# A change to a kernel

A Trainium2 kernel in raw Bass. Each change is traced through the code before it is run; then its result is given, and at the end why.

## The inputs

From the reference program:

~~~python
kernel_name = 'mk_gnn_preln_d2_gnn_r8_077df8'
~~~

The reference program's inputs, by name, type and shape:

~~~text
x: float32 [6250, 256]
src: int32 [206250]
dst: int32 [206250]
edge_attr_10: float32 [206250, 10]
edge_attr_4: float32 [206250, 4]
edge_weight: float32 [206250]
L0_gnn_w1: float32 [256, 256]
L0_gnn_gamma1: float32 [256]
L0_gnn_beta1: float32 [256]
L0_gnn_w2: float32 [256, 256]
L0_gnn_eps_weight: float32 [1]
L0_gnn_gamma_h: float32 [256]
L0_gnn_beta_h: float32 [256]
L1_gnn_w_00_0: float32 [64, 64]
L1_gnn_w_11_0: float32 [64, 64]
L1_gnn_w_01_1: float32 [64, 64]
L1_gnn_w_10_1: float32 [64, 64]
L1_gnn_fc_w1: float32 [10, 64]
L1_gnn_fc_w2: float32 [64, 1]
~~~

## The kernel

This version passes the check below. Parts that the changes do not touch are left out, as marked.

~~~python
import concourse.bass as bass
from concourse import mybir
from concourse.alu_op_type import AluOpType as ALU
from contextlib import ExitStack
N, E, D, MUL = 6250, 206250, 256, 64
P = 128
J = 4
SB_EDGES = P * J
SLOTS = 4
SB = -(-(-(-E // SB_EDGES)) // SLOTS) * SLOTS
STEPS = SB // SLOTS
W = 32
PAIRS = -(-N // (2 * P))
NPAD = PAIRS * 2 * P
FAR = 8192
CH = 400
NCH = NPAD // CH
LAST = N - (NCH - 1) * CH
EMB, HID = 10, 64
KROUND = 256
EPS = 1e-5
SILU_NORM = 1.679177
NEIGHBOURS = 16.0
DST_TILES = -(-SB // P)
f32, i32, bf16 = mybir.dt.float32, mybir.dt.int32, mybir.dt.bfloat16
ACT = mybir.ActivationFunctionType
AX = mybir.AxisListType
FEATURES = [MUL + 3 * i for i in range(MUL)] + list(range(MUL)) + [MUL + 3 * i + v for v in (1, 2) for i in range(MUL)]
PARTS = ((0, (2, 3)), (1, (0, 1)), (2, (1, 2)), (3, (3, 1)), (0, (0, 1)))
WK_BLOCKS = ((0, 0, 2, "w_10_1"), (0, 1, 3, "w_10_1"), (1, 0, 1, "w_11_0"), (1, 1, 0, "w_01_1"),
             (2, 0, 2, "w_01_1"), (2, 1, 1, "w_11_0"), (3, 0, 1, "w_11_0"), (3, 1, 3, "w_01_1"),
             (4, 0, 0, "w_10_1"), (4, 1, 1, "w_00_0"))
class Memory:
    def __init__(self, nc, ctx):
        def sb(name, shape, dt=f32):
            return ctx.enter_context(nc.sbuf_tensor(name, shape, dt))
        def dram(name, shape):
            return nc.dram_tensor(name, shape, f32).ap()
        self.big = sb("big", [P, 5 * NPAD])
        self.acc = self.big[:, :].rearrange("p (k n) -> p k n", k=5)
        self.agg3 = self.big[:, 0:3 * NPAD].rearrange("p (k n) -> p k n", k=3)
        self.deg = self.agg3[:, 2, :]
        at = [3 * NPAD]
        def part(n):
            at[0] += n
            assert at[0] <= 5 * NPAD
            return self.big[:, at[0] - n:at[0]]
        self.w_edge = part((SB + 1) * J)
        self.attr = part(SB * J * 4).rearrange("p (t j c) -> p t j c", j=J, c=4)
        self.w1T = part(2 * D).rearrange("p (k o) -> p k o", k=2)
        self.w2T = part(2 * D).rearrange("p (k o) -> p k o", k=2)
        self.emb = part(SLOTS * P).rearrange("p (u e) -> p u e", u=SLOTS)
        self.hid = part(2 * 2 * P).rearrange("p (b q e) -> p b q e", b=2, q=2)
# ... lines 54 to 63 stand in the diff
        self.rel = sb("rel", [P, SB + 1, J])
        self.coef = sb("coef", [P, SB + 1, J, 4])
        self.sel = sb("sel", [P, 2, J, 4, W])
        self.stage = self.coef[:, 0:2 * 5 * 2 * P // (4 * J), :, :].rearrange("p (b x) j c -> p b (x j c)", b=2)\
            .rearrange("p b (k n) -> p b k n", k=5)
        def early(k):
            n = SB_EDGES // (4 * J)
            return self.coef[:, n * k:n * (k + 1), :, :].rearrange("p t j c -> p (t j c)")
        tiles = self.coef[:, 0:2 * DST_TILES * SB_EDGES // (4 * J), :, :].rearrange("p t j c -> p (t j c)")
        tiles = tiles.rearrange("p (z k e) -> p z k e", z=2, k=DST_TILES)
        self.dst_f, self.dst_z = tiles[:, 0], tiles[:, 1]
        self.diag_span, self.diag_min = early(2 * DST_TILES), early(2 * DST_TILES + 1)
        self.hT = self.sel[:, :, :, :, :].rearrange("p b j c n -> p b (j c n)")
        self.maskf = sb("maskf", [P, 2, J, W])
        self.maskb = sb("maskb", [P, 2, J, W], bf16)
        self.agg_sb = sb("agg_sb", [P, 2, D + MUL])
        self.base_bc = sb("base_bc", [P, DST_TILES * P])
        self.base_f = sb("base_f", [1, SB])
        self.base_i = sb("base_i", [1, SB], i32)
        self.rounds_i = sb("rounds_i", [1, 1], i32)
        self.iota0 = sb("iota0", [P, W])
        self.iota = sb("iota", [P, W])
        self.wk = sb("wk", [P, 5, D])
        self.fc2 = sb("fc2", [P, 2])
        self.ident = sb("ident", [P, P])
        self.ones = sb("ones", [P, P])
# ... lines 90 to 93 left out
        self.mv = sb("mv", [P, 2, 2])
        self.scale = sb("scale", [P, 2])
        self.shift = sb("shift", [P, 2])
        self.tmp2 = sb("tmp2", [P, 2])
        self.st6 = sb("st6", [P, 2, 2, 6])
        self.tmv = sb("tmv", [P, 2, 2, 2])
        self.rstd = sb("rstd", [P, 2, 2])
        self.nmr = sb("nmr", [P, 2, 2])
        self.std = sb("std", [P, 2, 2])
        self.eps_bn = sb("eps_bn", [P, 1])
        self.colmin = sb("colmin", [P, DST_TILES])
        self.colspan = sb("colspan", [P, DST_TILES])
        self.spanmax = sb("spanmax", [P, 1])
        self.thresh = sb("thresh", [P, KROUND])
        self.rounds_f = sb("rounds_f", [P, 1])
        self.ps = [ctx.enter_context(nc.psum_tensor(f"bank{i}", [P, 512], f32)) for i in range(8)]
        self.g_tab = dram("g_tab", [NPAD, D])
        self.xh_tab = dram("xh_tab", [NPAD, D])
        self.x2_tab = dram("x2_tab", [NPAD, D])
        self.h2_tab = dram("h2_tab", [NPAD, D])
def sems(nc, ctx, *names):
    return [ctx.enter_context(nc.semaphore(n)) for n in names]
def pair_rows(table, i):
# ... lines 117 to 141 stand in the diff
    nc.vector.reciprocal(m.rstd[:, b, :], m.std[:, b, :]).then_inc(chain, 1)
    dve.wait_ge(chain, 2 * i + 2)
    nc.vector.scalar_tensor_tensor(m.nmr[:, b, :], m.tmv[:, b, :, 0], -1.0, m.rstd[:, b, :],
                                   ALU.mult, ALU.mult).then_inc(ready, 1)
def root(nc, m, act, var_ready, std_ready, i, b):
    act.wait_ge(var_ready, i + 1)
    nc.scalar.activation(m.std[:, b, :], m.tmv[:, b, :, 1], ACT.Sqrt, bias=m.eps_bn[:, 0:1]).then_inc(std_ready, 1)
# ... lines 149 to 161 stand in the diff
        hT_bank = [m.ps[b] for b in range(2)]
# ... lines 163 to 169 stand in the diff
        def _(sp):
            def store_g(i, b):
                sp.wait_ge(g_sb, i + 1)
                sp.sem_inc(mark_s, 1)
                sp.dma_start(pair_rows(m.g_tab, i), g_t[:, b]).then_inc(g_out[b], 16)
            def store_xh(i, b):
# ... lines 176 to 192 stand in the diff
                sp.wait_ge(sem[1], 16 * half)
        @block.vector
        def _(dve):
            steps = [0]
            def link(ins):
                steps[0] += 1
                ins.then_inc(tail, 1)
                dve.wait_ge(tail, steps[0])
            def hT_out(i, b, first):
                dve.wait_ge(hT_ready, i + 1)
# ... lines 203 to 267 stand in the diff
                act.sem_inc(mark_a, 1)
# ... lines 269 to 290 stand in the diff
            first_addend(PAIRS - 2, 1)
            first_addend(PAIRS - 1, 0)
        @block.tensor
        def _(pe):
            def transpose_h(i, b, first):
                pe.wait_ge(h_ready, i + 1)
                if not first:
                    pe.wait_ge(hT_sb, i - 1)
                pe.sem_inc(mark_pe, 1)
                for a in range(2):
                    for k in range(2):
                        last = nc.tensor.transpose(hT_bank[b][:, 2 * P * k + P * a:2 * P * k + P * (a + 1)],
                                                   h_t[:, b, a, P * k:P * (k + 1)], m.ident[:, :])
                last.then_inc(hT_ready, 1)
            def multiply(i, b, first):
                pe.wait_ge(hT_sb, i + 1)
                if not first:
                    pe.wait_ge(g_sb, i - 1)
                pe.sem_inc(mark_pe, 1)
                for a in range(2):
                    for k in range(2):
                        last = nc.tensor.matmul(g_bank[b][:, D * a:D * (a + 1)],
                                                m.hT[:, b, 2 * P * k + P * a:2 * P * k + P * (a + 1)],
                                                m.w1T[:, k, :], start=(k == 0), stop=(k == 1))
                last.then_inc(g_ready, 1)
            def transpose_g(i, b, first):
                pe.wait_ge(g_sb, i + 1)
                if not first:
                    pe.wait_ge(addend, i - 1)
                pe.sem_inc(mark_pe, 1)
                for a in range(2):
                    for k in range(2):
# ... lines 323 to 372 stand in the diff
    rounds = eng.value_load(m.rounds_i[0:1, 0:1], min_val=1, max_val=KROUND)
    with eng.Fori(0, rounds) as r:
        with eng.Fori(0, STEPS) as i:
            for u in range(SLOTS):
                body(r * SB + i * SLOTS + u, i * SLOTS + u, u, r * STEPS + i)
def sweep(nc, m, layer, table, idx_rows, emb_rows):
    first = layer == 1
    tag = f"e{layer}_"
    ctx = ExitStack()
    with ctx:
        names = ("idx_landed", "emb_landed", "rows_landed")
        idx_landed, emb_landed, rows_landed = (sems(nc, ctx, *(f"{tag}{n}{u}" for u in range(SLOTS))) for n in names)
        (sel_ready, sums_ready, sums_sb, sumsT_ready, added, hid_ready, hid_sb, rad_ready, rad_sb, chain, mask_ready,
         mark_d, mark_pe, mark_p, mark_s) = sems(nc, ctx, *(tag + n for n in (
             "sel_ready", "sums_ready", "sums_sb", "sumsT_ready", "added", "hid_ready", "hid_sb", "rad_ready",
             "rad_sb", "chain", "mask_ready", "mark_d", "mark_pe", "mark_p", "mark_s")))
        block = ctx.enter_context(nc.Block())
        width = W if first else 4 * W
        sums = [m.ps[b][0:width, 0:D] for b in range(2)]
        sumsT = [m.ps[2 + b][:, 0:3 * W] for b in range(2)]
        hidden = [m.ps[4 + b][:, 0:2 * P] for b in range(2)]
        radial = [m.ps[6 + b][:, 0:J] for b in range(2)]
        sums_out = [(m.agg_sb0 if first else m.agg_sb)[0:width, b, :] for b in range(2)]
        accs = m.agg3 if first else m.acc
        @block.sync
        def _(sp):
            def step(g, t, u, n):
                sp.wait_ge(sums_sb, g + 1)
                sp.sem_inc(mark_s, 1)
                sp.dma_start(m.idx[:, u, :], idx_rows[bass.ds(t, 1), :, :].rearrange("t p j -> p (t j)")).then_inc(idx_landed[u], 16)
                if first:
                    sp.wait_ge(hid_sb, g + 1)
                    sp.sem_inc(mark_s, 1)
                    sp.dma_start(m.emb[0:J * EMB, u, :], emb_rows[bass.ds(t, 1), :, :].rearrange("t k e -> k (t e)")).then_inc(emb_landed[u], 16)
# ... lines 407 to 409 left out
            def step(g, t, u, n):
                pool.wait_ge(idx_landed[u], 16 * n + 16)
                pool.sem_inc(mark_p, 1)
                for j in range(J):
                    pool.indirect_dma_start(out=m.rows[:, u, j, :], out_offset=None, in_=table,
                                            in_offset=bass.IndirectOffsetOnAxis(ap=m.idx[:, u, j:j + 1], axis=0),
                                            bounds_check=N - 1, oob_is_err=False).then_inc(rows_landed[u], 16)
            superblocks(nc, pool, m, step)
        @block.tensor
        def _(pe):
            def step(g, t, u, n):
                b = u % 2
                if first:
# ... lines 423 to 425 left out
                    for q in range(2):
                        last = nc.tensor.matmul(hidden[b][:, P * q:P * (q + 1)], m.fc1[0:J * EMB, P * q:P * (q + 1)],
                                                m.emb[0:J * EMB, u, :], start=True, stop=True)
                    last.then_inc(hid_ready, 1)
                pe.wait_ge(rows_landed[u], 16 * J * (n + 1))
# ... lines 431 to 433 left out
                for j in range(J):
                    sel = m.sel0[:, b, j, :] if first else m.sel[:, b, j, :, :].rearrange("p c n -> p (c n)")
                    last = nc.tensor.matmul(sums[b], sel, m.rows[:, u, j, :], start=(j == 0), stop=(j == J - 1))
                last.then_inc(sums_ready, 1)
                if first:
# ... lines 439 to 441 left out
                    for q in range(2):
                        last = nc.tensor.matmul(radial[b][:, 2 * q:2 * q + 2], m.hid[:, b, q, :], m.fc2[:, :],
                                                start=True, stop=True)
                    last.then_inc(rad_ready, 1)
# ... lines 446 to 453 left out
                if first:
                    for k in range(2):
                        last = nc.tensor.transpose(sumsT[b][:, W * k:W * (k + 1)], sums_out[b][:, P * k:P * (k + 1)],
                                                   m.ident[0:W, 0:W])
                else:
                    for q, (_, (col, _)) in enumerate(PARTS[:4]):
                        last = nc.tensor.transpose(m.ps[2 + b][:, P * q:P * (q + 1)],
                                                   sums_out[b][:, MUL * col:MUL * (col + 2)], m.ident[:, :])
                last.then_inc(sumsT_ready, 1)
            superblocks(nc, pe, m, step)
        @block.scalar
        def _(act):
# ... lines 466 to 468 left out
            def step(g, t, u, n):
                b = u % 2
                if first:
                    act.wait_ge(hid_ready, g + 1)
                    nc.scalar.activation(m.hid[:, b, :, :], hidden[b].rearrange("p (q e) -> p q e", q=2), ACT.Silu,
                                         scale=EMB ** -0.5).then_inc(hid_sb, 1)
                act.wait_ge(sums_ready, g + 1)
                if not first:
                    nc.scalar.activation(sums_out[b][:, D:D + MUL], sums[b][:, MUL:2 * MUL], ACT.Copy)
                nc.scalar.activation(sums_out[b][:, 0:D], sums[b], ACT.Copy).then_inc(sums_sb, 1)
            superblocks(nc, act, m, step)
        @block.vector
        def _(dve):
            dve.sem_inc(added, 2)
            dve.sem_inc(rad_sb, 2)
            def select(t, b, step, masks):
                mask = m.maskb[:, b] if first else m.maskf[:, b]
                rel = m.rel[:, bass.ds(t, 1), :].rearrange("p t j -> p (t j)")
                nc.vector.tensor_tensor(mask, m.iota[:, :].unsqueeze(1).to_broadcast([P, J, W]),
                                        rel.unsqueeze(2).to_broadcast([P, J, W]), ALU.is_equal).then_inc(mask_ready, 1)
                dve.wait_ge(mask_ready, masks + 1)
                if first:
                    w = m.w_edge[:, bass.ds(t * J, J)]
                    nc.vector.tensor_tensor(m.sel0[:, b], mask, w.unsqueeze(2).to_broadcast([P, J, W]),
                                            ALU.mult).then_inc(sel_ready, 1)
                else:
                    c = m.coef[:, bass.ds(t, 1), :, :].rearrange("p t j c -> p (t j) c")
                    nc.vector.tensor_tensor(m.sel[:, b], mask.unsqueeze(2).to_broadcast([P, J, 4, W]),
                                            c.unsqueeze(3).to_broadcast([P, J, 4, W]), ALU.mult).then_inc(sel_ready, 1)
# ... lines 498 to 501 left out
            nc.vector.tensor_copy(m.base_i[:, :], m.base_bc[0:1, 0:SB]).then_inc(chain, 1)
            dve.wait_ge(chain, 1)
            select(0, 0, 0, 0)
            rounds = dve.value_load(m.rounds_i[0:1, 0:1], min_val=1, max_val=KROUND)
            with dve.Fori(0, rounds) as r:
                with dve.Fori(0, STEPS) as i:
                    for u in range(SLOTS):
                        g, t, b = r * SB + i * SLOTS + u, i * SLOTS + u, u % 2
                        base = dve.value_load(m.base_i[0:1, bass.ds(t, 1)], min_val=0, max_val=NPAD - W)
                        select(t + 1, 1 - b, g + 1, g + 1)
                        if first:
                            dve.wait_ge(rad_ready, g + 1)
                            dve.sem_inc(mark_d, 1)
                            nc.vector.tensor_tensor(m.coef[:, bass.ds(t, 1), :, :].rearrange("p t j c -> p (t j) c"),
                                                    m.attr[:, bass.ds(t, 1), :, :].rearrange("p t j c -> p (t j) c"),
                                                    radial[b].unsqueeze(2).to_broadcast([P, J, 4]), ALU.mult).then_inc(rad_sb, 1)
# ... lines 518 to 526 left out
                        nc.vector.tensor_tensor(window, window, new, ALU.add).then_inc(added, 1)
                dve.wait_ge(sel_ready, (r + 1) * SB + 1)
                nc.vector.tensor_scalar_add(m.iota[:, :], m.iota[:, :], float(W))
                nc.vector.tensor_scalar(m.base_f[:, :], m.base_f[:, :], float(W), float(NPAD - W),
                                        ALU.add, ALU.min).then_inc(chain, 1)
                dve.wait_ge(chain, 2 * r + 2)
                nc.vector.tensor_copy(m.base_i[:, :], m.base_f[:, :]).then_inc(chain, 1)
                dve.wait_ge(chain, 2 * r + 3)
def batch_factors(nc, m, dve, chain, at0, var_ready, std_ready, gamma, beta):
    for k in range(2):
        last = nc.vector.bn_aggr(m.mv[:, k, :], m.stats[:, k, :, :].rearrange("p c s -> p (c s)"))
    last.then_inc(var_ready, 1)
    dve.wait_ge(std_ready, 1)
    nc.vector.reciprocal(m.scale[:, :], m.tmp2[:, :]).then_inc(chain, 1)
    dve.wait_ge(chain, at0 + 1)
    nc.vector.tensor_tensor(m.scale[:, :], m.scale[:, :], m.bn_par[:, gamma, :], ALU.mult).then_inc(chain, 1)
    dve.wait_ge(chain, at0 + 2)
    nc.vector.tensor_tensor(m.tmp2[:, :], m.mv[:, :, 0], m.scale[:, :], ALU.mult).then_inc(chain, 1)
    dve.wait_ge(chain, at0 + 3)
    return nc.vector.tensor_tensor(m.shift[:, :], m.bn_par[:, beta, :], m.tmp2[:, :], ALU.subtract)
def second_product(nc, m):
    ctx = ExitStack()
    with ctx:
        (relu_ready, mm_ready, out_sb, stats_done, chain, deg_floor, deg_root, deg_ready, scale_ready, var1, std1,
         var2, std2, mark_d, mark_pe) = sems(nc, ctx, *("p_" + n for n in (
# ... lines 552 to 568 left out
        def _(pe):
            def step(c, b, first, real):
                pe.wait_ge(relu_ready, c + 1)
                if not first:
                    pe.wait_ge(out_sb, c - 1)
                pe.sem_inc(mark_pe, 1)
                for k in range(2):
                    for q in range(2):
                        last = nc.tensor.matmul(banks[b][k], m.w2T[:, q, P * k:P * (k + 1)],
                                                m.agg3[:, q, bass.ds(c * CH, CH)], start=(q == 0), stop=(q == 1))
                last.then_inc(mm_ready, 1)
            chunks(pe, step)
        @block.scalar
        def _(act):
# ... lines 583 to 585 left out
            nc.scalar.activation(m.tmp2[:, :], m.mv[:, :, 1], ACT.Sqrt, bias=m.eps_bn[:, 0:1]).then_inc(std1, 1)
            act.wait_ge(scale_ready, 1)
            def step(c, b, first, real):
                for k in range(2):
                    chunk = m.agg3[:, k, bass.ds(c * CH, CH)]
                    last = nc.scalar.activation(chunk, chunk, ACT.Relu, bias=m.shift[:, k:k + 1], scale=m.scale[:, k:k + 1])
                last.then_inc(relu_ready, 1)
            chunks(act, step)
            act.wait_ge(var2, 1)
            nc.scalar.activation(m.tmp2[:, :], m.mv[:, :, 1], ACT.Sqrt, bias=m.eps_bn[:, 0:1]).then_inc(std2, 1)
        @block.vector
        def _(dve):
            def statistics(c, real):
                for k in range(2):
                    last = nc.vector.bn_stats(m.stats[:, k, bass.ds(c, 1), :].rearrange("p c s -> p (c s)"),
# ... lines 601 to 606 left out
            batch_factors(nc, m, dve, chain, 0, var1, std1, 0, 1).then_inc(scale_ready, 1)
# ... lines 608 to 610 left out
            def step(c, b, first, real):
                dve.wait_ge(mm_ready, c + 1)
                for k in range(2):
                    last = nc.vector.tensor_tensor(m.agg3[:, k, bass.ds(c * CH, CH)], banks[b][k],
                                                   m.deg[:, bass.ds(c * CH, CH)], ALU.mult)
                last.then_inc(out_sb, 1)
                dve.wait_ge(out_sb, c + 1)
                dve.sem_inc(mark_d, 1)
                last = statistics(c, real)
                if at(c, NCH - 1):
                    last.then_inc(stats_done, 1)
# ... lines 622 to 624 left out
def between(nc, m):
    ctx = ExitStack()
    with ctx:
        xh_in = sems(nc, ctx, "b_xh_in0", "b_xh_in1")
        out_s = sems(nc, ctx, "b_out0", "b_out1")
        relu_ready, turned, x2_ready, var_ready, std_ready, factors, h2_ready, chain, mark_pe, mark_a, mark_d, mark_s = sems(
# ... lines 631 to 634 left out
        def _(sp):
            def store(i, b):
                sp.wait_ge(x2_ready, i + 1)
                sp.sem_inc(mark_s, 1)
                sp.dma_start(pair_rows(m.x2_tab, i), x2[:, b]).then_inc(out_s[b], 16)
                sp.wait_ge(h2_ready, i + 1)
                sp.sem_inc(mark_s, 1)
                sp.dma_start(pair_rows(m.h2_tab, i), h2[:, b]).then_inc(out_s[b], 16)
            def step(i, b, s, first):
                if not first:
                    sp.wait_ge(x2_ready, i - 1)
                sp.dma_start(xh[:, b], pair_rows(m.xh_tab, i)).then_inc(xh_in[b], 16)
                if at(i, 1) or not first:
                    store(i - 1, 1 - b)
            node_pairs(sp, step)
            store(PAIRS - 1, 0)
            sp.wait_ge(out_s[0], 32 * (PAIRS // 2 + 1))
            sp.wait_ge(out_s[1], 32 * (PAIRS // 2))
        @block.scalar
        def _(act):
            def step(i, b, s, first):
                if not first:
                    act.wait_ge(turned, i - 1)
                    act.sem_inc(mark_a, 1)
                for k in range(2):
                    last = nc.scalar.activation(relu[:, b, k, :], m.agg3[:, k, bass.ds(i * (2 * P), 2 * P)], ACT.Relu,
                                                bias=m.shift[:, k:k + 1], scale=m.scale[:, k:k + 1])
                last.then_inc(relu_ready, 1)
                if not (first and i == 0):
                    norm(i - 1, 1 - b)
            def norm(i, b):
                root(nc, m, act, var_ready, std_ready, i, b)
                act.wait_ge(factors, i + 1)
                for a in range(2):
                    last = nc.scalar.activation(h2[:, b, a, :], x2[:, b, a, :], ACT.Relu,
                                                bias=m.nmr[:, b, a:a + 1], scale=m.rstd[:, b, a:a + 1])
                last.then_inc(h2_ready, 1)
# ... lines 672 to 674 left out
        def _(pe):
            def step(i, b, s, first):
                pe.wait_ge(relu_ready, i + 1)
                if not first:
                    pe.wait_ge(x2_ready, i - 1)
                pe.sem_inc(mark_pe, 1)
                for a in range(2):
                    for k in range(2):
                        last = nc.tensor.transpose(m.ps[b][:, D * a + P * k:D * a + P * (k + 1)],
                                                   relu[:, b, k, P * a:P * (a + 1)], m.ident[:, :])
                last.then_inc(turned, 1)
            node_pairs(pe, step)
        @block.vector
        def _(dve):
            nc.vector.tensor_copy(m.coef[:, SB, :, :], m.coef[:, 0, :, :])
            def step(i, b, s, first):
                dve.wait_ge(xh_in[b], 16 * s + 16)
                dve.wait_ge(turned, i + 1)
                if not first:
                    dve.wait_ge(h2_ready, i - 1)
                    dve.wait_ge(out_s[b], 32 * s)
                nc.vector.tensor_tensor(x2[:, b], m.ps[b][:, :].rearrange("p (a f) -> p a f", a=2), xh[:, b],
                                        ALU.add).then_inc(x2_ready, 1)
                dve.wait_ge(x2_ready, i + 1)
                moments(nc, m, dve, chain, var_ready, std_ready, factors, mark_d, i, b, x2[:, b],
                        None if first else h2_ready)
# ... lines 701 to 705 left out
def output(nc, m, out):
    ctx = ExitStack()
    with ctx:
        x2_in = sems(nc, ctx, "o_x2_in0", "o_x2_in1")
        out_s = sems(nc, ctx, "o_out0", "o_out1")
        staged, mm_ready, y_ready, mark_a, mark_pe, mark_p = sems(
# ... lines 712 to 715 left out
        def _(sp):
            def step(i, b, s, first):
                if not first:
                    sp.wait_ge(y_ready, i - 1)
                sp.dma_start(m.tile_in[:, b], pair_rows(m.x2_tab, i)).then_inc(x2_in[b], 16)
# ... lines 721 to 723 left out
            def step(i, b, s, first):
                if not first:
                    act.wait_ge(mm_ready, i - 1)
                    act.sem_inc(mark_a, 1)
                nc.scalar.activation(stage[:, b], m.acc[:, :, bass.ds(i * (2 * P), 2 * P)], ACT.Copy).then_inc(staged, 1)
            node_pairs(act, step)
        @block.tensor
        def _(pe):
            def step(i, b, s, first):
                pe.wait_ge(staged, i + 1)
                if not first:
                    pe.wait_ge(y_ready, i - 1)
                pe.sem_inc(mark_pe, 1)
                for a in range(2):
                    for n, (k, c0, c1) in enumerate(((1, 0, P), (0, P, D), (2, MUL, 3 * MUL), (3, MUL, D), (4, 0, P))):
                        last = nc.tensor.matmul(m.ps[b][:, D * a + c0:D * a + c1], stage[:, b, k, P * a:P * (a + 1)],
                                                m.wk[:, k, c0:c1], start=(n == 0), stop=(n == 4))
                last.then_inc(mm_ready, 1)
            node_pairs(pe, step)
        @block.vector
        def _(dve):
            def step(i, b, s, first):
                dve.wait_ge(x2_in[b], 16 * s + 16)
                dve.wait_ge(mm_ready, i + 1)
                if not first:
                    dve.wait_ge(out_s[b], 16 * s)
                nc.vector.tensor_tensor(m.tile_out[:, b], m.tile_in[:, b], m.ps[b][:, :].rearrange("p (a f) -> p a f", a=2),
                                        ALU.add).then_inc(y_ready, 1)
            node_pairs(dve, step)
        @block.gpsimd
        def _(pool):
            half = PAIRS // 2
            rest = N - (PAIRS - 1) * 2 * P
            def step(i, b, s, first):
                pool.wait_ge(y_ready, i + 1)
                pool.sem_inc(mark_p, 1)
                if isinstance(i, int) and i == PAIRS - 1:
                    assert rest <= P
                    pool.dma_start(out[i * 2 * P:N, :], m.tile_out[0:rest, b, 0, :]).then_inc(out_s[b], 16)
                else:
                    pool.dma_start(pair_rows(out, i), m.tile_out[:, b]).then_inc(out_s[b], 16)
# ... lines 765 to 767 left out
def build(nc, x, idx_rows, dst_rows, emb_rows, out, **w):
    ctx = ExitStack()
# ... lines 770 to 777 left out
def kernel(x, src, dst, edge_attr_10, edge_attr_4, edge_weight, L0_gnn_w1, L0_gnn_gamma1, L0_gnn_beta1, L0_gnn_w2,
# ... lines 779 to 798 left out
    fc2 = np.zeros((P, 2), np.float32)
# ... lines 800 to 802 left out
    wk = np.zeros((P, 5, D), np.float32)
    for k, part, column, name in WK_BLOCKS:
# ... lines 805 to 830 left out
~~~

## The check

Each version is built for the chip and then run in the instruction-level simulator with its race detector on. The run must end, and the outputs must be finite and agree with the reference within bounds. A version can fail by a data race, a semaphore race, a deadlock, NaN or inf, wrong values, a read of memory that it has not written, or a refusal by the build. The simulator fills memory that was never written with NaN and refuses most reads of bytes that still belong to an earlier tile. The race detector takes semaphore waits and drains, with what follows from them, as order. Queue order serves between TensorE's matmuls and transposes, except in the row-tile case below; on another engine it does not order a compute instruction's write after an earlier compute instruction's read, whatever the distance. It also counts as data races, when nothing orders them, two engines on one PSUM bank and 32-partition quadrant, reads included; two matmuls from different row tiles of one tiling mode into one bank and quadrant; and two Pool instructions in which different Q7 cores both read or both write the same 16 partitions, the cores being counted from each operand's start partition. A wait on an engine's compute instruction covers its earlier compute instructions. Most reads of SBUF or PSUM bytes last written under another tensor's name are refused, padding included.

## Change 1, to the kernel above

~~~diff
--- before.py
+++ after.py
@@ -54,10 +54,12 @@
         self.fc1 = part(4 * HID)
         self.sel0 = part(2 * J * W).rearrange("p (b j n) -> p b j n", b=2, j=J)
         self.agg_sb0 = part(2 * D).rearrange("p (b f) -> p b f", b=2)
+        more = part(2 * 2 * D).rearrange("p (b t f) -> p b t f", b=2, t=2)
         self.rows = sb("rows", [P, SLOTS, J, D])
         self.idx = sb("idx", [P, SLOTS, J], i32)
         pair = self.rows[:, :, :, :].rearrange("p (a b) (c t) f -> p a b c t f", a=2, c=2)
         self.tile_in = pair[:, 0, 0]
+        self.x_in = [self.tile_in[:, 0], self.tile_in[:, 1], more[:, 0], more[:, 1]]
         self.tile_mid = pair[:, 0, 1]
         self.tile_out = pair[:, 1, 0]
         self.tile_aux = pair[:, 1, 1]
@@ -117,25 +119,21 @@
     return table[bass.ds(i * (2 * P), 2 * P), :].rearrange("(a p) f -> p a f", p=P)
 def at(i, *steps):
     return isinstance(i, int) and i in steps
-def node_pairs(eng, step, peeled=2):
-    half = PAIRS // 2
-    assert PAIRS % 2 == 1 and peeled % 2 == 0
+def node_pairs(eng, step, peeled=2, unroll=2):
+    assert PAIRS % unroll == 1 and peeled % unroll == 0
     for i in range(peeled):
-        step(i, i % 2, i // 2, i < 2)
-    with eng.Fori(peeled // 2, half) as s:
-        for b in range(2):
-            step(2 * s + b, b, s, False)
-    step(PAIRS - 1, 0, half, False)
-def moments(nc, m, dve, chain, var_ready, std_ready, ready, mark, i, b, src, factors_read,
-            meanwhile=None):
+        step(i, i % unroll, i // unroll, i < 2)
+    with eng.Fori(peeled // unroll, PAIRS // unroll) as s:
+        for b in range(unroll):
+            step(unroll * s + b, b, s, False)
+    step(PAIRS - 1, 0, PAIRS // unroll, False)
+def moments(nc, m, dve, chain, var_ready, std_ready, ready, mark, i, b, src, factors_read):
     nc.vector.bn_stats(m.st6[:, b, 0, :], src[:, 0, :])
     nc.vector.bn_stats(m.st6[:, b, 1, :], src[:, 1, :]).then_inc(chain, 1)
     dve.wait_ge(chain, 2 * i + 1)
     dve.sem_inc(mark, 1)
     nc.vector.bn_aggr(m.tmv[:, b, 0, :], m.st6[:, b, 0, :])
     nc.vector.bn_aggr(m.tmv[:, b, 1, :], m.st6[:, b, 1, :]).then_inc(var_ready, 1)
-    if meanwhile:
-        meanwhile()
     if factors_read is not None:
         dve.wait_ge(factors_read, i - 1)
     dve.wait_ge(std_ready, i + 1)
@@ -149,13 +147,14 @@
 def prepare(nc, m, w, x, dst_rows):
     ctx = ExitStack()
     with ctx:
-        x_in = sems(nc, ctx, "n_x_in0", "n_x_in1")
+        x_in = sems(nc, ctx, *(f"n_x_in{b}" for b in range(4)))
+        dst_in = sems(nc, ctx, *(f"n_dst_in{k}" for k in range(DST_TILES)))
         g_out = sems(nc, ctx, "n_g_out0", "n_g_out1")
         xh_out = sems(nc, ctx, "n_xh_out0", "n_xh_out1")
-        (zeroed, small_in, early_in, table_in, dst_in, dst_step, col_ready, spread, fixed, chain, tail, var_ready, std_ready,
+        (constants, small_in, early_in, table_in, made, col_ready, spread, chain, tail, var_ready, std_ready,
          factors, h_ready, xh_ready, hT_ready, hT_sb, g_ready, g_sb, gT_ready, addend, mark_a, mark_d, mark_pe,
          mark_p, mark_s) = sems(nc, ctx, *("n_" + n for n in (
-             "zeroed", "small_in", "early_in", "table_in", "dst_in", "dst_step", "col_ready", "spread", "fixed",
+             "constants", "small_in", "early_in", "table_in", "made", "col_ready", "spread",
              "chain", "tail", "var_ready", "std_ready", "factors", "h_ready", "xh_ready", "hT_ready", "hT_sb",
              "g_ready", "g_sb", "gT_ready", "addend", "mark_a", "mark_d", "mark_pe", "mark_p", "mark_s")))
         block = ctx.enter_context(nc.Block())
@@ -163,7 +162,7 @@
         g_bank = [m.ps[2 + b] for b in range(2)]
         gT_bank = [m.ps[4 + b] for b in range(2)]
         spans, bases = m.ps[6], m.ps[7]
-        x_t, h_t, xh_t, g_t = m.tile_in, m.tile_mid, m.tile_out, m.tile_aux
+        x_t, h_t, xh_t, g_t = m.x_in, m.tile_mid, m.tile_out, m.tile_aux
         half = PAIRS // 2
         alpha = (2.0 * MUL) ** -0.5
         @block.sync
@@ -176,17 +175,18 @@
                 sp.wait_ge(xh_ready, i + 1)
                 sp.sem_inc(mark_s, 1)
                 sp.dma_start(pair_rows(m.xh_tab, i), xh_t[:, b]).then_inc(xh_out[b], 16)
-            def step(i, b, s, first):
-                if not first:
-                    sp.wait_ge(xh_ready, i - 1)
-                sp.dma_start(x_t[:, b], pair_rows(x, i)).then_inc(x_in[b], 16)
-                if at(i, 1) or not first:
-                    store_xh(i - 1, 1 - b)
-                if not (first or at(i, 2)):
-                    store_g(i - 3, 1 - b)
-            node_pairs(sp, step, peeled=4)
-            store_xh(PAIRS - 1, 0)
-            for i in range(PAIRS - 3, PAIRS):
+            def step(i, u, s, first):
+                if not at(i, 0, 1, 2, 3):
+                    sp.wait_ge(xh_ready, i - 3)
+                sp.dma_start(x_t[u], pair_rows(x, i)).then_inc(x_in[u], 16)
+                if not first:
+                    store_xh(i - 2, u % 2)
+                if not at(i, 0, 1, 2, 3):
+                    store_g(i - 4, u % 2)
+            node_pairs(sp, step, peeled=4, unroll=4)
+            for i in range(PAIRS - 4, PAIRS):
+                if i >= PAIRS - 2:
+                    store_xh(i, i % 2)
                 store_g(i, i % 2)
             for sem in (xh_out, g_out):
                 sp.wait_ge(sem[0], 16 * (half + 1))
@@ -203,65 +203,78 @@
                 if not first:
                     dve.wait_ge(g_ready, i - 1)
                 nc.vector.tensor_copy(m.hT[:, b, :], hT_bank[b][:, :]).then_inc(hT_sb, 1)
-            def step(i, b, s, first):
-                src = x_t[:, b]
-                dve.wait_ge(x_in[b], 16 * s + 16)
-                moments(nc, m, dve, chain, var_ready, std_ready, factors, mark_d, i, b, src,
-                        None if first else h_ready,
-                        (lambda: hT_out(i - 1, 1 - b, first or at(i, 2))) if not at(i, 0) else None)
-                if at(i, 7):
-                    superblock_spans()
-            def superblock_spans():
-                dve.wait_ge(dst_step, 4)
-                nc.vector.tensor_reduce(m.colmin[:, :], m.dst_f, AX.X, ALU.min)
-                link(nc.vector.tensor_reduce(m.colspan[:, :], m.dst_z, AX.X, ALU.max))
-                link(nc.vector.tensor_tensor(m.colspan[:, :], m.colspan[:, :], m.colmin[:, :], ALU.subtract))
+            def step(i, u, s, first):
+                b = u % 2
+                dve.wait_ge(x_in[u], 16 * s + 16)
+                moments(nc, m, dve, chain, var_ready, std_ready, factors, mark_d, i, b, x_t[u],
+                        None if first else h_ready)
+                if not at(i, 0):
+                    hT_out(i - 1, 1 - b, first or at(i, 2))
+                aside(i)
+            def aside(i):
                 for k in range(DST_TILES):
-                    for diag, col in ((m.diag_span, m.colspan), (m.diag_min, m.colmin)):
-                        last = nc.vector.tensor_scalar(diag[:, P * k:P * (k + 1)], m.ident[:, :], col[:, k:k + 1],
-                                                       None, ALU.mult)
-                last.then_inc(col_ready, 1)
-            node_pairs(dve, step, peeled=8)
+                    if at(i, k + 1):
+                        dve.wait_ge(dst_in[k], 16)
+                        link(nc.vector.tensor_copy(m.dst_f[:, k, :], m.dst_f[:, k, :].bitcast(i32)))
+                    if at(i, k + 2):
+                        link(nc.vector.scalar_tensor_tensor(m.dst_z[:, k, :], m.dst_f[:, k, :], float(FAR),
+                                                            m.dst_f[:, k, :], ALU.is_lt, ALU.mult))
+                        nc.vector.tensor_reduce(m.colmin[:, k:k + 1], m.dst_f[:, k, :], AX.X, ALU.min)
+                    if at(i, k + 3):
+                        link(nc.vector.tensor_reduce(m.colspan[:, k:k + 1], m.dst_z[:, k, :], AX.X, ALU.max))
+                if at(i, DST_TILES + 3):
+                    dve.wait_ge(constants, 3)
+                    link(nc.vector.tensor_tensor(m.colspan[:, :], m.colspan[:, :], m.colmin[:, :], ALU.subtract))
+                    for k in range(DST_TILES):
+                        for diag, col in ((m.diag_span, m.colspan), (m.diag_min, m.colmin)):
+                            last = nc.vector.tensor_scalar(diag[:, P * k:P * (k + 1)], m.ident[:, :], col[:, k:k + 1],
+                                                           None, ALU.mult)
+                    last.then_inc(col_ready, 1)
+                if at(i, DST_TILES + 4):
+                    dve.wait_ge(small_in, 16 * 5)
+                    nc.vector.tensor_scalar_mul(m.fc2[:, :], m.fc2[:, :], SILU_NORM / HID ** 0.5 / NEIGHBOURS ** 0.5)
+                    link(nc.vector.tensor_scalar_mul(m.wk[:, :, :], m.wk[:, :, :], alpha))
+                    for k, part, column, name in WK_BLOCKS:
+                        if name == "w_11_0":
+                            block_of_k = m.wk[MUL * part:MUL * (part + 1), k, MUL * column:MUL * (column + 1)]
+                            nc.vector.tensor_scalar_mul(block_of_k, block_of_k, 3.0 ** -0.5)
+                if at(i, DST_TILES + 5):
+                    dve.wait_ge(spread, 1)
+                    dve.wait_ge(constants, 5)
+                    link(nc.vector.tensor_scalar_min(m.base_bc[:, :], bases[:, 0:DST_TILES * P], float(NPAD - W)))
+                    link(nc.vector.tensor_reduce(m.spanmax[:, :], spans[:, 0:DST_TILES * P], AX.X, ALU.max))
+                if at(i, DST_TILES + 6):
+                    link(nc.vector.tensor_scalar(m.thresh[:, :], m.thresh[:, :], m.spanmax[:, 0:1], None, ALU.is_le))
+                    link(nc.vector.tensor_reduce(m.rounds_f[:, :], m.thresh[:, :], AX.X, ALU.add))
+                    nc.vector.tensor_scalar_add(m.rounds_i[0:1, :], m.rounds_f[0:1, :], 1.0)
+                    dve.wait_ge(table_in, 48)
+                    rel = m.rel[:, :, :].rearrange("p t j -> p (t j)")
+                    link(nc.vector.tensor_copy(rel, rel.bitcast(i32)))
+                if at(i, DST_TILES + 7):
+                    link(nc.vector.tensor_tensor(m.rel[:, 0:SB, :], m.rel[:, 0:SB, :],
+                                                 m.base_bc[:, 0:SB].unsqueeze(2).to_broadcast([P, SB, J]), ALU.subtract))
+                    nc.vector.tensor_scalar_add(m.rel[:, SB, :], m.rel[:, 0, :], -float(W))
+            node_pairs(dve, step, peeled=12, unroll=4)
             hT_out(PAIRS - 1, 0, False)
-            dve.wait_ge(small_in, 16 * 5)
-            nc.vector.tensor_scalar_mul(m.fc2[:, :], m.fc2[:, :], SILU_NORM / HID ** 0.5 / NEIGHBOURS ** 0.5)
-            nc.vector.tensor_scalar_mul(m.wk[:, :, :], m.wk[:, :, :], alpha).then_inc(fixed, 1)
-            dve.wait_ge(fixed, 1)
-            for k, part, column, name in WK_BLOCKS:
-                if name == "w_11_0":
-                    block_of_k = m.wk[MUL * part:MUL * (part + 1), k, MUL * column:MUL * (column + 1)]
-                    nc.vector.tensor_scalar_mul(block_of_k, block_of_k, 3.0 ** -0.5)
-            dve.wait_ge(spread, 1)
-            link(nc.vector.tensor_scalar_min(m.base_bc[:, :], bases[:, 0:DST_TILES * P], float(NPAD - W)))
-            link(nc.vector.tensor_reduce(m.spanmax[:, :], spans[:, 0:DST_TILES * P], AX.X, ALU.max))
-            link(nc.vector.tensor_scalar(m.thresh[:, :], m.thresh[:, :], m.spanmax[:, 0:1], None, ALU.is_le))
-            link(nc.vector.tensor_reduce(m.rounds_f[:, :], m.thresh[:, :], AX.X, ALU.add))
-            nc.vector.tensor_scalar_add(m.rounds_i[0:1, :], m.rounds_f[0:1, :], 1.0)
-            dve.wait_ge(table_in, 48)
-            rel = m.rel[:, :, :].rearrange("p t j -> p (t j)")
-            link(nc.vector.tensor_copy(rel, rel.bitcast(i32)))
-            link(nc.vector.tensor_tensor(m.rel[:, 0:SB, :], m.rel[:, 0:SB, :],
-                                         m.base_bc[:, 0:SB].unsqueeze(2).to_broadcast([P, SB, J]), ALU.subtract))
-            nc.vector.tensor_scalar_add(m.rel[:, SB, :], m.rel[:, 0, :], -float(W))
         @block.scalar
         def _(act):
             act.dma_start(m.w1T, w["w1T"]).then_inc(early_in, 16)
             act.dma_start(m.eps_w[:, :], w["eps"].to_broadcast([P, 1])).then_inc(early_in, 16)
-            act.wait_ge(zeroed, 3)
+            act.wait_ge(constants, 1)
             for k in range(DST_TILES):
                 rows = min(P, SB - P * k)
-                act.dma_start(m.dst_f[0:rows, k, :].bitcast(i32), dst_rows[P * k:P * k + rows, :]).then_inc(dst_in, 16)
+                act.dma_start(m.dst_f[0:rows, k, :].bitcast(i32), dst_rows[P * k:P * k + rows, :]).then_inc(dst_in[k], 16)
             act.dma_start(m.rel[:, :, :].rearrange("p t j -> p (t j)").bitcast(i32), w["dst_slots"]).then_inc(table_in, 16)
             act.dma_start(m.w_edge, w["edge_weight"]).then_inc(table_in, 16)
             act.dma_start(m.attr.rearrange("p t j c -> p (t j c)"), w["edge_attr_4"]).then_inc(table_in, 16)
             for to, name in ((m.w2T, "w2T"), (m.bn_par[:, :, :], "bn_par"), (m.wk[:, :, :], "wk"),
                              (m.fc1[0:J * EMB, :], "fc1"), (m.fc2[:, :], "fc2")):
                 act.dma_start(to, w[name]).then_inc(small_in, 16)
-            def g_evac(i, b, s, first):
+            def g_evac(i, b, stored, first):
                 act.wait_ge(g_ready, i + 1)
                 if not first:
                     act.wait_ge(gT_ready, i - 1)
-                    act.wait_ge(g_out[b], 16 * s)
+                    act.wait_ge(g_out[b], 16 * stored)
                 nc.scalar.activation(g_t[:, b], g_bank[b][:, :].rearrange("p (a f) -> p a f", a=2), ACT.Copy).then_inc(g_sb, 1)
             def first_addend(i, b):
                 act.wait_ge(gT_ready, i + 1)
@@ -269,22 +282,24 @@
                 nc.scalar.activation(m.agg3[:, 0:2, bass.ds(i * (2 * P), 2 * P)],
                                      gT_bank[b][:, :].rearrange("p (k n) -> p k n", k=2), ACT.Copy,
                                      scale=m.eps_w[:, 0:1]).then_inc(addend, 1)
-            def step(i, b, s, first):
+            def step(i, u, s, first):
+                b = u % 2
                 root(nc, m, act, var_ready, std_ready, i, b)
-                if not first:
-                    g_evac(i - 2, b, s - 1, at(i, 2, 3))
-                if not (first or at(i, 2)):
-                    first_addend(i - 3, 1 - b)
                 act.wait_ge(factors, i + 1)
                 if not first:
                     act.wait_ge(hT_ready, i - 1)
                     act.wait_ge(xh_ready, i - 1)
                 for a in range(2):
-                    last = nc.scalar.activation(h_t[:, b, a, :], x_t[:, b, a, :], ACT.Relu,
+                    last = nc.scalar.activation(h_t[:, b, a, :], x_t[u][:, a, :], ACT.Relu,
                                                 bias=m.nmr[:, b, a:a + 1], scale=m.rstd[:, b, a:a + 1])
                 last.then_inc(h_ready, 1)
+                if not first:
+                    g_evac(i - 2, b, 2 * s + u // 2 - 1, at(i, 2, 3))
+                if not (first or at(i, 2)):
+                    first_addend(i - 3, 1 - b)
+            act.wait_ge(constants, 2)
             act.wait_ge(early_in, 32)
-            node_pairs(act, step, peeled=4)
+            node_pairs(act, step, peeled=4, unroll=4)
             g_evac(PAIRS - 2, 1, half - 1, False)
             first_addend(PAIRS - 3, 0)
             g_evac(PAIRS - 1, 0, half, False)
@@ -323,50 +338,44 @@
                         last = nc.tensor.transpose(gT_bank[b][:, 2 * P * k + P * a:2 * P * k + P * (a + 1)],
                                                    g_t[:, b, a, P * k:P * (k + 1)], m.ident[:, :])
                 last.then_inc(gT_ready, 1)
-            def step(i, b, s, first):
+            def step(i, u, s, first):
+                b = u % 2
                 transpose_h(i, b, first)
                 if not at(i, 0):
                     multiply(i - 1, 1 - b, first or at(i, 2))
                 if not first:
                     transpose_g(i - 2, b, at(i, 2, 3))
-            pe.wait_ge(zeroed, 2)
+                if at(i, DST_TILES + 3):
+                    pe.wait_ge(col_ready, 1)
+                    nc.tensor.matmul(spans[:, 0:DST_TILES * P], m.ones[:, :], m.diag_span, start=True, stop=True)
+                    nc.tensor.matmul(bases[:, 0:DST_TILES * P], m.ones[:, :], m.diag_min, start=True, stop=True).then_inc(spread, 1)
+            pe.wait_ge(constants, 4)
             pe.wait_ge(early_in, 32)
-            node_pairs(pe, step, peeled=4)
+            node_pairs(pe, step, peeled=8, unroll=4)
             multiply(PAIRS - 1, 0, False)
             transpose_g(PAIRS - 2, 1, False)
             transpose_g(PAIRS - 1, 0, False)
-            pe.wait_ge(col_ready, 1)
-            nc.tensor.matmul(spans[:, 0:DST_TILES * P], m.ones[:, :], m.diag_span, start=True, stop=True)
-            nc.tensor.matmul(bases[:, 0:DST_TILES * P], m.ones[:, :], m.diag_min, start=True, stop=True).then_inc(spread, 1)
         @block.gpsimd
         def _(pool):
-            nc.gpsimd.memset(m.dst_f[:, DST_TILES - 1, :], 0.0).then_inc(zeroed, 1)
-            nc.gpsimd.memset(m.eps_bn[:, :], EPS).then_inc(zeroed, 1)
-            nc.gpsimd.memset(m.ident[:, :], 0.0).then_inc(dst_step, 1)
-            pool.wait_ge(dst_step, 1)
+            nc.gpsimd.memset(m.dst_f[:, DST_TILES - 1, :], 0.0).then_inc(constants, 1)
+            nc.gpsimd.memset(m.eps_bn[:, :], EPS).then_inc(constants, 1)
+            nc.gpsimd.memset(m.ident[:, :], 0.0).then_inc(made, 1)
+            pool.wait_ge(made, 1)
             nc.gpsimd.affine_select(out=m.ident[:, :], in_=m.ident[:, :], compare_op=ALU.not_equal, fill=1.0,
-                                    base=0, pattern=[[-1, P]], channel_multiplier=1).then_inc(zeroed, 1)
-            nc.gpsimd.memset(m.ones[:, :], 1.0)
+                                    base=0, pattern=[[-1, P]], channel_multiplier=1).then_inc(constants, 1)
+            nc.gpsimd.memset(m.ones[:, :], 1.0).then_inc(constants, 1)
             nc.gpsimd.iota(m.iota0[:, :], pattern=[[1, W]], base=0, channel_multiplier=0,
                            allow_small_or_imprecise_dtypes=True)
             nc.gpsimd.iota(m.thresh[:, :], pattern=[[W, KROUND]], base=W, channel_multiplier=0,
-                           allow_small_or_imprecise_dtypes=True)
-            def step(i, b, s, first):
+                           allow_small_or_imprecise_dtypes=True).then_inc(constants, 1)
+            def step(i, u, s, first):
+                b = u % 2
                 pool.wait_ge(h_ready, i + 1)
                 if not first:
-                    pool.wait_ge(xh_out[b], 16 * s)
+                    pool.wait_ge(xh_out[b], 16 * (2 * s + u // 2))
                 pool.sem_inc(mark_p, 1)
-                nc.gpsimd.tensor_tensor(xh_t[:, b], x_t[:, b], h_t[:, b], ALU.add).then_inc(xh_ready, 1)
-                if at(i, 2):
-                    pool.wait_ge(dst_in, 16 * DST_TILES)
-                    nc.gpsimd.tensor_copy(m.dst_f, m.dst_f.bitcast(i32)).then_inc(dst_step, 1)
-                if at(i, 3):
-                    pool.wait_ge(dst_step, 2)
-                    nc.gpsimd.tensor_scalar(m.dst_z, m.dst_f, float(FAR), None, ALU.is_lt).then_inc(dst_step, 1)
-                if at(i, 4):
-                    pool.wait_ge(dst_step, 3)
-                    nc.gpsimd.tensor_tensor(m.dst_z, m.dst_z, m.dst_f, ALU.mult).then_inc(dst_step, 1)
-            node_pairs(pool, step, peeled=6)
+                nc.gpsimd.tensor_tensor(xh_t[:, b], x_t[u], h_t[:, b], ALU.add).then_inc(xh_ready, 1)
+            node_pairs(pool, step, peeled=4, unroll=4)
             nc.gpsimd.memset(m.ones_b[:, :], 1.0)
             nc.gpsimd.memset(m.deg, 0.0)
 def superblocks(nc, eng, m, body):
~~~

### Trace

1. Hunks in order.
- Memory: adds `more` (1024 columns of `big`) and the list `m.x_in` of four input slots.
- `node_pairs`: gains `unroll`. `moments`: loses `meanwhile`.
- `prepare` semaphores: `x_in` grows to 4, `dst_in` becomes 4, `constants` and `made` replace `zeroed`, `dst_step` and `fixed`.
- SP: x is loaded into four slots; xh is stored two steps late, g four.
- DVE: `hT_out` moves after `moments`; `aside(i)` takes over the dst work from Pool and the former tail.
- ACT: `dst_in[k]` per tile; `g_evac` and `first_addend` follow the h activation.
- PE: the spans/bases matmuls (banks 6 and 7) move into step 7.
- Pool: `constants` counts 1 to 5; the dst conversions go.

2. Sizes. SB = 404, PAIRS = 25, NPAD = 6400, DST_TILES = 4. `part` offsets after 3*NPAD run: 1620, 8084, 8596, 9108, 9620, 10132, 10388, 10644, 11156, then `more` to 12180. The limit is 12800, so the assert holds. `agg3` ends at 3*NPAD, so `first_addend` and the `deg` memset never touch `more`. `pair[:, 0, 0]` is [P, c, t, f], so `tile_in[:, 0]` and `more[:, 0]` are both [P, 2, 256], which `x_t[u][:, a, :]` fits.

3. Loop helper. 25 % 4 = 1 and 25 % 2 = 1. Peeled 4, 8 and 12 give Fori(1,6), (2,6) and (3,6), then step(24, 0, 6). Callers that keep unroll=2 get Fori(1,12) and step(24, 0, 12), as before. The remaining `moments` call in `between` passes twelve positional arguments and no `meanwhile`, so it fits. The semaphore tuple has 25 targets and 25 names.

4. Can the x load overwrite a slot still being read? `sp.wait_ge(xh_ready, i - 3)` at i=4 waits for 1, which is Pool's add of pair 0. Pool waited `h_ready` 1, ACT had waited `factors` 1, and DVE issued that after `bn_stats` of pair 0. All three readers are covered. A middle trip i=14 waits 11 (pair 10, slot 2); i=24 waits 21 (pair 20, slot 0). DVE waits `16 * s + 16`: at i=24 that is 112, seven loads of slot 0. Only one load is in flight per semaphore.

5. Store counts. SP emits xh(i-2) from i=2 and g(i-4) from i=4. After step 24 xh is done to 22 and g to 20; the tail gives g21, g22, xh23, g23, xh24, g24. Even stores number 13 = half+1 and odd 12, which match the final waits. Pool waits `16 * (2 * s + u // 2)`: i=2 gives 16 (xh0), i=7 gives 48 (xh1, xh3, xh5), i=24 gives 192 (evens 0 to 22). `g_evac(i-2)` waits `2 * s + u // 2 - 1`: i=4 gives 1 (g0), i=23 gives 10 (odd 1 to 19), i=24 gives 11. Tail calls use 11 and 12, which g21 and g22 complete.

6. Does the later storing deadlock? ACT step i needs `g_out` covering g(i-4), issued in SP step i after xh(i-2). That store waits for Pool(i-2), which needs h(i-2) and xh(i-4), the latter stored in SP step i-2. g(i-4) needs `g_evac(i-4)`, from ACT step i-2. All are earlier. `g_evac(i-2)` needs multiply(i-2) in PE step i-1, which needs `hT_out(i-2)` in DVE step i-1 and h(i-1) from ACT step i-1. DVE moments(i) needs root(i), behind ACT step i-1, which needs multiply(i-3) and transpose_g(i-4), both PE step i-2. No cycle appears, and the tail follows the same order: SP's g21 needs only ACT step 23.

7. Reuse of small tiles. `h_t[b]` is rewritten after `hT_ready` and `xh_ready` reach i-1. `m.hT[b]` waits `g_ready` two pairs back by the old formula. `rstd`/`nmr` wait `h_ready` i-1. Is `tmv[b]` safe, since `bn_aggr(i)` precedes that wait? The `chain` wait 2i+1 on `bn_stats` covers every earlier DVE instruction, including the nmr read of pair i-2. `link` uses `tail`, so `chain` counts 2i+1 and 2i+2 stay exact.

8. `aside` by hand. i=1 converts tile 0. i=2 makes `dst_z` 0 and colmin 0, then converts tile 1. i=3 reduces colspan 0. Tile 3 goes through i=4, 5, 6. Each producer is linked before its reader; colmin 3 (i=5, unlinked) is covered by the linked reduce at i=6. i=7 subtracts, linked, and writes the diagonals. The expression `(dst_f < 8192) * dst_f` equals the former Pool pair. Tile 3's rows 20 to 127 come from Pool's memset under `coef`; ACT waited `constants` 1 before the DMA, and DVE waits `dst_in[3]`, so both writes are ordered. The Trainium skill on the Vector engine warns of partially overlapping operands in two-port mode; the in-place int-to-float copy overlaps exactly, element on element, so no half is shifted.

9. Constants. Pool increments: dst_f 1, eps_bn 2, ident 3, ones 4, thresh 5. Could one value be met by a different increment? All come from one engine in order, and a wait covers earlier ones. ACT waits 2 before `eps_bn`, PE 4 before ident and ones, DVE 3 before ident and 5 before thresh.

10. The PE insert. PE step 7 waits `col_ready` after multiply(6) and transpose_g(5). DVE reaches aside(7) needing only hT_ready 7 from PE step 6, and h(7) only needs moments(7). DVE at i=9 waits `spread`; before it, moments(9) needs ACT step 8, hence multiply(6) and transpose_g(5), both ahead of PE's wait. No cycle. Banks 6 and 7 are written only here and read by DVE after `spread`, whose increment on the second matmul covers the first. The output is 512 fp32, exactly one bank as the Trainium skill's PSUM page requires.

11. The rest of `aside`. i=8 scales fc2 and wk after 80, with wk linked before the block scaling. i=9 makes base_bc and spanmax, i=10 thresh, rounds and rel after `table_in` 48, i=11 subtracts base_bc and writes `rel[:, SB]` after a link. All indices lie below the peeled 12, so none is lost in the Fori.

12. The removed Pool blocks carried the `dst_in` and `dst_step` waits; each has a DVE replacement. The riskiest new access is the load into `x_t[u]` four pairs later, closed by `sp.wait_ge(xh_ready, i - 3)`. Second is the mid-stream `col_ready`/`spread` handshake, closed by its place after multiply and transpose_g. Forecast: the version should pass; what remains is in lines not printed.

Verdict before the run: it passes the check (chance of passing: 88 in 100).

### Result

The version passed the check.

## Why change 1 passed

A near version failed with a data race:

~~~text
RaceCondition: Single-core race (core 0)
READ(eps_bn) without proper synchronization with prior op WRITE(eps_bn) which is Pool instruction #6, but this READ is only synchronized with Pool instructions through #5.
Prior Instruction I-1054 :  PL Memset out=[dt.float32@eps_bn_set:[[1, 128], [1, 1]]] mode=Const constant=925353388  update:S[n_zeroed]++1
Current Instruction I-582 : ACT Activation wait:S[n_var_ready]>=1 out=[dt.float32@std_set:[[4, 128], [1, 2]]] in=[dt.float32@tmv_set+1:[[8, 128], [2, 2]], dt.float32@eps_bn_set:[[1, 128], [1, 1]], 1, 0] func=ActivationFunctionType.Sqrt  update:S[n_std_ready]++1
Prior Instruction Traceback:
  File
~~~

From that version to this one (the hunks that bear on the fault; 4 others are left out):

~~~diff
--- before.py
+++ after.py
@@ -260,5 +261,5 @@
             act.dma_start(m.w1T, w["w1T"]).then_inc(early_in, 16)
             act.dma_start(m.eps_w[:, :], w["eps"].to_broadcast([P, 1])).then_inc(early_in, 16)
-            act.wait_ge(zeroed, 1)
+            act.wait_ge(constants, 1)
             for k in range(DST_TILES):
                 rows = min(P, SB - P * k)
@@ -297,4 +298,5 @@
                 if not (first or at(i, 2)):
                     first_addend(i - 3, 1 - b)
+            act.wait_ge(constants, 2)
             act.wait_ge(early_in, 32)
             node_pairs(act, step, peeled=4, unroll=4)
@@ -356,15 +358,15 @@
         @block.gpsimd
         def _(pool):
-            nc.gpsimd.memset(m.dst_f[:, DST_TILES - 1, :], 0.0).then_inc(zeroed, 1)
-            nc.gpsimd.memset(m.eps_bn[:, :], EPS).then_inc(zeroed, 1)
+            nc.gpsimd.memset(m.dst_f[:, DST_TILES - 1, :], 0.0).then_inc(constants, 1)
+            nc.gpsimd.memset(m.eps_bn[:, :], EPS).then_inc(constants, 1)
             nc.gpsimd.memset(m.ident[:, :], 0.0).then_inc(made, 1)
             pool.wait_ge(made, 1)
             nc.gpsimd.affine_select(out=m.ident[:, :], in_=m.ident[:, :], compare_op=ALU.not_equal, fill=1.0,
-                                    base=0, pattern=[[-1, P]], channel_multiplier=1).then_inc(zeroed, 1)
-            nc.gpsimd.memset(m.ones[:, :], 1.0).then_inc(zeroed, 1)
+                                    base=0, pattern=[[-1, P]], channel_multiplier=1).then_inc(constants, 1)
+            nc.gpsimd.memset(m.ones[:, :], 1.0).then_inc(constants, 1)
             nc.gpsimd.iota(m.iota0[:, :], pattern=[[1, W]], base=0, channel_multiplier=0,
                            allow_small_or_imprecise_dtypes=True)
             nc.gpsimd.iota(m.thresh[:, :], pattern=[[W, KROUND]], base=W, channel_multiplier=0,
-                           allow_small_or_imprecise_dtypes=True)
+                           allow_small_or_imprecise_dtypes=True).then_inc(constants, 1)
             def step(i, u, s, first):
                 b = u % 2
~~~

The easiest break was ACT's first read of `eps_bn`. The change lowers ACT's early wait from `act.wait_ge(zeroed, 3)`, which in the starting kernel covered all three increments, to `act.wait_ge(constants, 1)`. That covers only the memset of `dst_f`; `eps_bn` carries the second increment. `act.wait_ge(constants, 2)` before `node_pairs` restores the order.

The near version lacks that line. Its message names the pair: Pool's Memset of `eps_bn` (I-1054, Pool instruction #6) and ACT's Sqrt (I-582), "only synchronized with Pool instructions through #5". The Sqrt's own wait, `n_var_ready`>=1, comes from DVE, which by pair 0 has waited only on x's load and its own `chain`, so no Pool order reaches ACT through it. `early_in` counts ACT's own DMAs.

The deciding rule is the check's: a wait on an engine's compute instruction orders the instruction whose increment it needs and that engine's earlier compute instructions, not the next one. The message confirms it.

The added `constants` 5 guards `thresh`. It looks redundant: from pair 4 on, DVE's `x_in` wait already follows `sp.wait_ge(xh_ready, i - 3)`, hence a Pool add issued after the iota. A version lacking only that wait is not run.

On a chip. No chip run of this version is shown, and a pass in the simulator leaves that open.

The trace in hindsight. The forecast was right. Step 9 decided it: "ACT waits 2 before `eps_bn`" is the exact guard the near version lacks. Steps 4 to 6 close the other real risks; their counts (112, 48, 192, 10, 11) recount correctly.

Step 10 has false words. "h(7) only needs moments(7)": ACT also waits `hT_ready` 6 and `xh_ready` 6, and stands behind `g_evac(4)`. "needing only hT_ready 7": `hT_out(6)` also waits `g_ready` 5. `g_evac(4)` also waits `g_out`, from SP's store of g2 in SP step 6. All of these come from PE steps up to 6, from Pool or from that store, so no cycle follows. "written only here": `radial` in `sweep` also uses banks 6 and 7, though within `prepare` the words hold.

The result settles the handshake and store-count doubts for the simulator. No decisive step rested on left-out lines.

To carry over. When a change lowers an engine's wait on a shared setup counter, number the increments and check that the write of each constant the engine reads is still ordered before that engine's first read, by a wait or a drain or what follows from them.
